# A change to a kernel

A Trainium2 kernel in raw Bass. Each change is traced through the code before it is run; then its result is given, and at the end why.

## The inputs

From the reference program:

~~~python
kernel_name = 'mk_adaln_d1_jaxref_r4_04c994'
~~~

The reference program's inputs, by name, type and shape:

~~~text
L0_attn_hidden_states: float32 [4, 512, 512]
L0_attn_Wq: float32 [512, 384]
L0_attn_Wk: float32 [512, 384]
L0_attn_Wv: float32 [512, 768]
L0_attn_Wa: float32 [512, 6]
L0_attn_Wb: float32 [512, 6]
L0_attn_Wg: float32 [512, 768]
L0_attn_Wo: float32 [768, 512]
L0_attn_conv_wq: float32 [384, 4]
L0_attn_conv_wk: float32 [384, 4]
L0_attn_conv_wv: float32 [768, 4]
L0_attn_A_log: float32 [6]
L0_attn_dt_bias: float32 [6]
L0_attn_norm_weight: float32 [128]
L0_ffn_w_gate: float32 [2048, 512]
L0_ffn_w_up: float32 [2048, 512]
L0_ffn_w_down: float32 [512, 2048]
L0_c: float32 [4, 512]
L0_wmod: float32 [512, 3072]
~~~

## The kernel

This version passes the check below. Parts that the changes do not touch are left out, as marked.

~~~python
# ... lines 1 to 3 stand in the diff
NB, SEQ, D, H, DK, DV, FF = 4, 512, 512, 6, 64, 128, 2048
NS = SEQ // 128
HEADS = [0, 2, 4, 1, 3, 5]
EPS = 1e-5
NT1 = 19
CONSTS = ["ident", "SG", "LE", "CH0", "CH1"]
def constants():
    i = np.arange(128)
    r, c = i[:, None], i[None, :]
# ... lines 13 to 44 left out
def build(nc, x, W1, cw, dtb, alog, nw, Wo, cT, wmod, wg, cst, out):
# ... lines 46 to 48 left out
    def at(off, shape, dt=f32):
        names[0] += 1
        n = 4
        for s in shape[1:]:
            n *= s
        assert off % 32 == 0 and off + n <= 229216, (off, n)
        return nc.alloc_sbuf_tensor_at(f"t{names[0]}", shape, dt, offset=off)
# ... lines 56 to 58 left out
        def new(self, shape, dt=f32):
            n = 4
            for s in shape[1:]:
                n *= s
            t = at(self.p, shape, dt)
            self.p += (n + 31) // 32 * 32
            return t
# ... lines 66 to 69 left out
    scrN = nc.dram_tensor("scrN", (NB, SEQ, D), f32).ap()
    M = Map(16384)
# ... lines 72 to 74 left out
    C = {n: cs[:, i * 128:(i + 1) * 128] for i, n in enumerate(CONSTS)}
# ... lines 76 to 81 left out
    ident = C["ident"]
# ... lines 83 to 85 left out
    modT = M.new([128, 4, 4, NB])
# ... lines 87 to 96 left out
    top = M.p
    A_ = Map(top)
    Hhi, Hlo = A_.new([128, NB, 4, SEQ], f32r), A_.new([128, NB, 4, SEQ], f32r)
# ... lines 100 to 109 left out
    P_at = [top - (4 - i) * 12288 for i in range(4)]
# ... lines 111 to 116 left out
    p_off = top - NS * 24 * 128 * 4
# ... lines 118 to 153 left out
    XB = [B_.new([128, D]) for _ in range(2)]
    Woh = B_.new([128, H, D], f32r)
    wol_off = B_.p
    Wot = B_.new([128, H, D])
    Wol = at(wol_off, [128, H, D], f32r)
    gaB = B_.new([128, 2, D])
    XN1 = [B_.new([128, D]) for _ in range(2)]
    YB = [B_.new([128, D]) for _ in range(2)]
    assert B_.p <= 229216, B_.p
# ... lines 163 to 190 stand in the diff
    def pair(i):
        return PSt[:, 2 * i:2 * i + 2, 0:384].rearrange("p a (m t) -> p a m t", m=3)
    def run(i):
# ... lines 194 to 200 stand in the diff
            sems[name] = nc.alloc_semaphore(name)
        return sems[name]
    def at_least(tok):
        return sem(tok[0]), tok[1]
    plan, count = [], {}
    def step(kind, **f):
        f["kind"] = kind
        plan.append(f)
        return f
    def tick(name, by=1):
        count[name] = count.get(name, 0) + by
        return name, count[name]
    def bc(ap, axis, shape):
        return ap.unsqueeze(axis).broadcast_to(shape)
    order = [s * 4 + b for b in range(4) for s in range(4)]
# ... lines 216 to 236 left out
    def release(i, tok):
        bank_free[i] = tok
    wh = {"n": 0, "ring": 4, "free": {}}
    def split_w(j):
        h = wh["n"] % wh["ring"]
        wh["n"] += 1
        step("split_w", j=j, h=h, free=wh["free"].get(h))
        tick("a_whi")
        tick("v_wlo")
        if j + 2 < NT1:
# ... lines 247 to 254 stand in the diff
        pairs["free"][p] = tok
    def k2_sum(half):
        p, free = take()
        step("k2", half=half, bank=4 + 2 * p, free=free)
        pfree(p, ("a_k2c", half + 1))
# ... lines 260 to 332 left out
    wh.update(n=1, ring=2, free={0: last_k, 1: last_k})
# ... lines 334 to 341 left out
        p, free = take()
# ... lines 343 to 395 left out
        for _ in range(4):
# ... lines 397 to 409 left out
        for _ in range(3):
# ... lines 411 to 413 left out
        for _ in range(3):
# ... lines 415 to 536 left out
        p, free = take()
        step(kind, u=u, p=p, free=free)
# ... lines 539 to 544 left out
    def slot_of(u):
        has_rec, has_prep, has_post, has_tail = u < 16, u < 15, 1 <= u <= 16, 2 <= u <= 17
        if has_prep:
            step("pr_exb", u=u + 1)
        if has_post:
            step("po_sq", u=u - 1)
        if has_tail:
            step("po_yg", u=u - 2)
        if has_rec:
            step("rec_x", u=u)
        if u < 14:
            step("load_u", u=u + 2)
        yield
        if has_post:
            step("po_ln", u=u - 1)
            step("po_os", u=u - 1)
        if has_prep:
            prep_1(u + 1)
        if has_rec:
            step("rec_d", u=u)
        yield
        if has_post:
            ringed("po_tr", u - 1, ("v_oz", u))
        if has_prep:
            prep_2(u + 1)
        if has_tail:
            step("po_stat", u=u - 2)
        if has_rec:
            step("rec_q", u=u)
            ringed("rec_s", u, ("v_s", u + 1))
            step("rec_o", u=u)
        if has_prep:
            step("rec_v", u=u + 1)
        yield
        if has_tail:
            step("po_xn", u=u - 2)
            if u < 16:
                step("load_xb", u=u)
        if has_post:
            ringed("po_wo", u - 1, ("v_yg", u))
        if u < 14:
            step("pr_gm", u=u + 2)
        if 1 <= u < 15:
            step("load_g", u=u + 1)
        yield
    def weave(*gens):
        gens = [g_ for g_ in gens if g_ is not None]
        while gens:
# ... lines 593 to 608 stand in the diff
    step("pr_gm", u=0)
    step("pr_exb", u=0)
    prep_1(0)
# ... lines 612 to 650 stand in the diff
        fs = []
        for jj in range(2):
            j = 2 * q + jj
            i1, i2 = gub["n"] % 4, (gub["n"] + 1) % 4
            gub["n"] += 2
            k = fcount["n"] % 4
            n = fcount["n"]
            fcount["n"] += 1
            step("gu_gate", j=j, b=b, bank=i1, free=gub["free"][i1], n=n)
            gub["free"][i1] = tick("a_si")
            for _ in range(each):
                next(nrm, None)
            step("gu_up", j=j, b=b, bank=i2, free=gub["free"][i2], n=n, f=k, ffree=f_free.get(k))
            gub["free"][i2] = tick("v_gf")
            for _ in range(each):
                next(nrm, None)
            fs.append((k, j, n))
# ... lines 668 to 677 stand in the diff
        if b == 3:
            for k, j, n in fs:
                gw_free[j % 4] = done
    gw_free = {}
# ... lines 682 to 706 stand in the diff
        return u // 4, u % 4
    def place(u):
# ... lines 709 to 726 left out
    def ho(t):
        return t[:, :, :].rearrange("p (a m) t -> p a (m t)", a=2)
# ... lines 729 to 737 stand in the diff
            for n in range(lo, hi):
                for b in range(2):
# ... lines 740 to 744 left out
        return list(vals.items())
    def sync(e):
        def load_x(n):
# ... lines 748 to 750 left out
            e.dma_start(X[n % 5][:, :], x[u % 4, (u // 4) * 128:(u // 4) * 128 + 128, :]).then_inc(sem(f"d_x{n % 5}"), 16)
# ... lines 752 to 760 left out
        for st in plan:
# ... lines 762 to 803 left out
                e.wait_ge(sem("v_gn"), 10)
                e.wait_ge(sem("v_turn"), 4)
# ... lines 806 to 821 left out
            elif kind == "load_u":
# ... lines 823 to 826 left out
                elif u >= 2:
                    e.wait_ge(sem("rec_x"), u - 1)
                    e.wait_ge(sem("pr_kq"), u - 1)
                    e.wait_ge(sem("v_prep"), u - 1)
                for tok in tiles_stored(u, 0, 9):
                    e.wait_ge(*at_least(tok))
# ... lines 833 to 836 left out
            elif kind == "load_g":
                u = st["u"]
                p, c = place(u)
                if u >= 2:
                    e.wait_ge(sem("v_oz"), u - 1)
                for tok in tiles_stored(u, 9, 15):
                    e.wait_ge(*at_least(tok))
# ... lines 844 to 854 left out
            elif kind == "load_xb":
                u = st["u"]
                p, c = place(u)
                if u >= 2:
                    e.wait_ge(sem("p_x1"), u - 1)
# ... lines 860 to 862 left out
            elif kind == "po_xn":
                u = st["u"]
                p, c = place(u)
                e.wait_ge(sem("p_x1"), u + 1)
                e.wait_ge(sem("v_xn1"), u + 1)
                for half in range(2):
                    rows = slice(64 * half, 64 * half + 64)
                    e.dma_start(scrN[2 * p + half, c * 64:c * 64 + 64, :],
                                XN1[u % 2][rows, :]).then_inc(sem(f"d_x1{u % 2}"), 16)
                    e.dma_start(scrX[2 * p + half, c * 64:c * 64 + 64, :],
                                YB[u % 2][rows, :]).then_inc(sem(f"d_x1{u % 2}"), 16)
            elif kind == "load_ff":
                e.wait_ge(*at_least(st["wait"]))
# ... lines 876 to 913 stand in the diff
        def mm(o, l, r_, start, stop):
            return e.matmul(o, l, r_, start=start, stop=stop, skip_group_check=True)
        def mm3(o, lh, ll, rh, rl, first, stop):
            mm(o, lh, rh, first, False)
            mm(o, ll, rh, False, False)
            return mm(o, lh, rl, False, stop)
        def tr(o, i, idn):
            return e.transpose(o, i, idn)
        for st in plan:
# ... lines 923 to 946 left out
                mm(bank(st["bank"])[0:4, :], fold, modn[:, r % 2, :], True, True).then_inc(sem("mod_fold"), 1)
            elif kind == "turn_x":
# ... lines 949 to 956 left out
                t.then_inc(sem("tr"), 1)
# ... lines 958 to 990 left out
            elif kind == "sums":
                bk = bank(4 + 2 * st["p"])
# ... lines 993 to 1009 left out
            elif kind == "inv_kk":
# ... lines 1011 to 1013 left out
                for m in range(3):
                    for half in range(2):
                        for par in range(2):
                            r_ = slice(64 * par, 64 * par + 64)
                            kk_ = kcols(u)[r_, m, 64 * half:64 * half + 64]
# ... lines 1019 to 1042 left out
            elif kind == "gate_pair":
                b = st["b"]
                e.wait_ge(sem("v_gn"), 10)
                if st["free"]:
                    e.wait_ge(*at_least(st["free"]))
                mm(bank(st["bank"]), selp[:, b * 128:(b + 1) * 128], gnat[:, 0, :], True, True).then_inc(sem("grow"), 1)
            elif kind == "gate_row":
# ... lines 1050 to 1055 stand in the diff
                s, w = unit(u)
                e.wait_ge(*at_least(st["free"]))
                e.wait_ge(sem("a_exb"), 2 * u + 2)
                for m in range(3):
                    tr(bank(4 + 2 * p)[:, m * 128:m * 128 + 128], EXb[:, m, :, :].rearrange("p a t -> p (a t)"), ident)
                for m in range(3):
                    t = tr(bank(5 + 2 * p)[:, m * 128:m * 128 + 128], kcols(u)[:, m, :], ident)
# ... lines 1063 to 1074 left out
            elif kind == "pr_kq":
# ... lines 1076 to 1087 left out
                t.then_inc(sem("pr_kq"), 1)
            elif kind == "rec_v":
                u = st["u"]
                if u:
                    e.wait_ge(sem("a_dl"), u)
# ... lines 1093 to 1102 left out
                e.wait_ge(sem("v_prep"), u + 1)
                if before(u):
                    e.wait_ge(sem("v_s"), before(u))
# ... lines 1106 to 1114 left out
            elif kind == "rec_d":
# ... lines 1116 to 1122 left out
                t.then_inc(sem("rec_d"), 1)
            elif kind == "rec_q":
                u = st["u"]
                pp = place(u)[0]
                if u:
                    e.wait_ge(sem("v_os"), u)
# ... lines 1129 to 1135 left out
            elif kind == "rec_s":
                u, p = st["u"], st["p"]
                e.wait_ge(*at_least(st["free"]))
                e.wait_ge(sem("a_dl"), u + 1)
# ... lines 1140 to 1146 left out
            elif kind == "rec_o":
# ... lines 1148 to 1153 left out
                t.then_inc(sem("rec_o"), 1)
            elif kind == "po_tr":
                u, p = st["u"], st["p"]
                e.wait_ge(*at_least(st["free"]))
                e.wait_ge(sem("v_os"), u + 1)
# ... lines 1159 to 1161 left out
            elif kind == "po_wo":
# ... lines 1163 to 1166 left out
                    e.wait_ge(sem("p_wo"), 3)
                for h_ in range(6):
# ... lines 1169 to 1191 stand in the diff
                w_ = j % 4
                n = 0 if kind == "gu_gate" else 1
# ... lines 1194 to 1200 stand in the diff
                            k == 0, k == 3)
# ... lines 1202 to 1209 stand in the diff
                for n, (k, j, _) in enumerate(st["fs"]):
                    t = mm3(bank(st["bank"]), FH[k][:, tk], FL[k][:, tk], Ghi[j % 4][:, 2, :], Glo[j % 4][:, 2, :],
                            n == 0, n == 1)
                t.then_inc(sem("down"), 1)
    def scalar(e):
        def act(o, i, f, **kw):
            return e.activation(o, i, f, **kw)
# ... lines 1217 to 1220 left out
        def modulate(n, i_sh, i_sc, u, bk, dst, name):
            for k in range(4):
                t = act(dst[:, k, :], bank(bk)[:, k * 128:(k + 1) * 128], ACT.Identity,
                        scale=modT[:, i_sc, k, u % 4:u % 4 + 1], bias=modT[:, i_sh, k, u % 4:u % 4 + 1])
            t.then_inc(sem(name), 1)
        wait_s = {}
        e.preload_act_table_set("silu_and_others")
        for st in plan:
# ... lines 1229 to 1242 left out
            elif kind == "mod":
                b, k = st["b"], st["k"]
                i = 4 * b + k
                e.wait_ge(sem("tr"), 4 * b + 4)
                if i == 0:
                    e.wait_ge(sem("v_turn"), 2)
                if i >= 4:
                    e.wait_ge(sem("p_lo"), i - 3)
                act(HF[k][:, :], bank(4 + k), ACT.Identity, scale=modT[:, 1, k, b:b + 1],
                    bias=modT[:, 0, k, b:b + 1]).then_inc(sem("a_mod"), 1)
                e.wait_ge(sem("a_mod"), i + 1)
                act(Hhi[:, b, k, :], HF[k][:, :], ACT.Copy).then_inc(sem("a_hi"), 1)
# ... lines 1255 to 1301 left out
            elif kind == "k_silu":
                b = st["b"]
                kk_ = kbatch(b)
                e.wait_ge(sem("v_tap"), 9 * (b + 1))
                act(kk_, kk_, ACT.Silu).then_inc(sem("a_ksi"), 1)
            elif kind == "k2_square":
                g_ = st["g"]
# ... lines 1309 to 1316 left out
            elif kind == "k2":
# ... lines 1318 to 1320 left out
                act(kq[rows, :], bank(st["bank"])[rows, :], ACT.Copy).then_inc(sem("a_k2c"), 1)
# ... lines 1322 to 1339 left out
            elif kind == "inv_kk":
# ... lines 1341 to 1345 left out
                for c in range(2):
                    q = slice(64 * c + 32, 64 * c + 64)
                    act(Am[q, s, w * 6:w * 6 + 6, :], Ab[u % 2][q, :, 0:32], ACT.Copy).then_inc(sem("a_am"), 1)
            elif kind == "merge_a":
                u, p = st["u"], st["p"]
                e.wait_ge(sem("merge_a"), u + 1)
                for c in range(2):
                    q = slice(64 * c, 64 * c + 32)
                    act(evict(u)[q, :, :], PSt[q, 4 + 2 * p + c, 0:192].rearrange("p (h t) -> p h t", h=6),
                        ACT.Copy).then_inc(sem("a_mg"), 1)
# ... lines 1356 to 1361 left out
            elif kind == "gate_pair":
                b = st["b"]
                e.wait_ge(sem("grow"), b + 1)
                act(gaB[:, b, :], bank(st["bank"]), ACT.Copy).then_inc(sem("a_grow"), 1)
# ... lines 1366 to 1373 stand in the diff
                n = st["n"]
                w_, wh_ = Wot[:, 2 * n:2 * n + 2, :], Woh[:, 2 * n:2 * n + 2, :]
# ... lines 1376 to 1380 left out
                act(w_, w_, ACT.Copy, scale=nwt[:, 0:1]).then_inc(sem("a_wo"), 1)
                e.wait_ge(sem("a_wo"), 2 * n + 1)
                act(wh_, w_, ACT.Copy).then_inc(sem("a_wo"), 1)
            elif kind == "pr_exb":
# ... lines 1385 to 1390 left out
                for dst, src in ((EXb, EGR[:, u, :]), (EXq, EX[:, 0, u, :])):
                    act(dst[:, :, :, :], bc(src.rearrange("p (a m) -> p m a", a=2), 3, [128, 3, 2, 64]),
                        ACT.Copy).then_inc(sem("a_exb"), 1)
# ... lines 1394 to 1400 left out
            elif kind == "rec_d":
                u = st["u"]
                e.wait_ge(sem("rec_d"), u + 1)
                if u:
                    e.wait_ge(sem("rec_o"), u)
                act(heads(dl[:, :, :]), pair(0), ACT.Copy).then_inc(sem("a_dl"), 1)
            elif kind == "po_sq":
                u = st["u"]
                e.wait_ge(sem("rec_o"), u + 1)
# ... lines 1410 to 1412 left out
            elif kind == "po_ln":
                u = st["u"]
                e.wait_ge(sem("v_ms"), u + 1)
                if u:
                    e.wait_ge(sem("v_os"), u)
# ... lines 1418 to 1420 left out
            elif kind == "po_tr":
                u = st["u"]
                e.wait_ge(sem("v_oz"), u + 1)
                if u:
                    e.wait_ge(sem("po_wo"), u)
                act(OZh[:, :, :], OZ[:, :, :], ACT.Copy).then_inc(sem("a_ozh"), 1)
            elif kind == "po_stat":
                u = st["u"]
                e.wait_ge(sem("v_paggr"), u + 1)
                stat(u, u, "a_p")
            elif kind == "split_ff":
# ... lines 1432 to 1478 stand in the diff
        def tt(o, a, b, op):
            return e.tensor_tensor(o, a, b, op)
        def ts(o, a, s1, s2, o1, o2):
            if s2 is None:
                return e.tensor_scalar(o, a, s1, None, o1)
            return e.tensor_scalar(o, a, s1, s2, o1, o2)
# ... lines 1485 to 1491 left out
        for st in plan:
# ... lines 1493 to 1496 left out
            elif kind == "norm":
                n = st["n"]
                if 2 <= n:
# ... lines 1500 to 1502 left out
                    if i >= 4:
                        e.wait_ge(sem("tr"), i - 3)
                    ts(XN[i % 4][:, :], X[i % 5][:, :], mv[:, u, 0:1], rs[:, u:u + 1], ALU.subtract,
                       ALU.mult).then_inc(sem("v_xn"), 1)
                if n < 16:
                    e.wait_ge(sem(f"d_x{n % 5}"), 16 * (n // 5 + 1))
# ... lines 1509 to 1517 left out
                e.tensor_copy(modn[:, r % 2, :], bank(st["bank"])).then_inc(sem("v_mod"), 1)
            elif kind == "mod_turn":
                e.wait_ge(sem("turn"), st["n"] + 1)
                dst = modT[:, st["dst"], :, :].rearrange("p k b -> p (k b)")
                if st["dst"] % 2:
                    ts(dst, bank(st["bank"])[:, 0:16], 1.0, None, ALU.add, None).then_inc(sem("v_turn"), 1)
                else:
                    e.tensor_copy(dst, bank(st["bank"])[:, 0:16]).then_inc(sem("v_turn"), 1)
# ... lines 1526 to 1531 left out
                    e.wait_ge(sem("v_gn"), 5)
                ts(sgn[:, :], src, 0.0, 2.0, ALU.is_ge, ALU.mult).then_inc(sem("v_gn"), 1)
                e.wait_ge(sem("v_gn"), k + 1)
                ts(sgn[:, :], sgn[:, :], -1.0, None, ALU.add, None).then_inc(sem("v_gn"), 1)
                e.wait_ge(sem("v_gn"), k + 2)
                tt(gnat[:, n, :], src, sgn[:, :], ALU.mult).then_inc(sem("v_gn"), 1)
                e.wait_ge(sem("v_gn"), k + 3)
                ts(gnat[:, n, :], gnat[:, n, :], 0.25, None, ALU.max, None).then_inc(sem("v_gn"), 1)
                e.wait_ge(sem("v_gn"), k + 4)
                tt(gnat[:, n, :], gnat[:, n, :], sgn[:, :], ALU.mult).then_inc(sem("v_gn"), 1)
# ... lines 1542 to 1639 left out
                e.wait_ge(sem("v_gn"), 10)
                e.wait_ge(sem("v_turn"), 4)
# ... lines 1642 to 1699 left out
                tt(Kd[u % 2][:, :, :, :], bank(5 + 2 * p)[:, 0:384].rearrange("p (m a t) -> p m a t", m=3, a=2), decay, ALU.mult).then_inc(sem("v_kd"), 1)
# ... lines 1701 to 1705 left out
                   U[u % 2][:, 0:3, :].rearrange("p m t -> p (m t)"), ALU.mult).then_inc(sem("v_prep"), 1)
            elif kind == "pr_kq":
                u, p = st["u"], st["p"]
                e.wait_ge(sem("pr_kq"), u + 1)
                if u >= 2:
                    e.wait_ge(sem("v_ms"), u - 1)
# ... lines 1712 to 1716 left out
                    e.wait_ge(sem("rec_o"), u - 1)
# ... lines 1718 to 1729 left out
                    e.wait_ge(sem("rec_d"), u)
# ... lines 1731 to 1737 left out
                tt(heads(S[:, 6 * pp:6 * pp + 6, :]), heads(Sg[:, :, :]), pair(2 + p), ALU.add).then_inc(sem("v_s"), 1)
            elif kind == "po_sq":
# ... lines 1740 to 1743 left out
                e.tensor_reduce(ssq[:, u % 2, :], O2[:, :, :], mybir.AxisListType.X, ALU.add).then_inc(sem("v_red"), 1)
                e.wait_ge(sem("v_red"), u + 1)
                e.wait_ge(sem("v_qn"), u + 1)
                tt(ssq[:, u % 2, :], ssq[:, u % 2, :], QN[:, u % 2, :], ALU.add).then_inc(sem("v_ms"), 1)
            elif kind == "po_os":
# ... lines 1749 to 1752 left out
                tt(heads(OS[:, :, :]), pair(1), bc(rso[:, :].rearrange("p (a m) -> p a m", a=2), 3, [128, 2, 3, 128]),
                   ALU.mult).then_inc(sem("v_os"), 1)
            elif kind == "po_tr":
# ... lines 1756 to 1760 left out
                tt(OZ[:, :, :].rearrange("p h t -> p (h t)"), run(2 + p), UG[u % 2][:, :, :].rearrange("p h t -> p (h t)"),
                   ALU.mult).then_inc(sem("v_oz"), 1)
            elif kind == "po_wo":
                yg_at[st["u"]] = st["p"]
            elif kind == "po_yg":
                u = st["u"]
                e.wait_ge(sem("po_wo"), u + 1)
                if u == 0:
                    e.wait_ge(sem("a_grow"), 2)
                if u >= 2:
                    e.wait_ge(sem(f"d_x1{u % 2}"), 64 * (u // 2))
                tt(YB[u % 2][:, :], bank(4 + 2 * yg_at[u]), gaB[:, place(u)[0], :], ALU.mult).then_inc(sem("v_yg"), 1)
            elif kind == "po_stat":
                u = st["u"]
                e.wait_ge(sem("p_x1"), u + 1)
                stats(u, u % 2, YB[u % 2][:, :], u, "v_p")
            elif kind == "po_xn":
                u = st["u"]
                e.wait_ge(sem("a_p"), 2 * u + 2)
                if u >= 2:
                    e.wait_ge(sem(f"d_x1{u % 2}"), 64 * (u // 2))
                ts(XN1[u % 2][:, :], YB[u % 2][:, :], mv[:, u, 0:1], rs[:, u:u + 1], ALU.subtract,
                   ALU.mult).then_inc(sem("v_xn1"), 1)
            elif kind == "split_ff":
                j = st["j"]
                if st.get("free"):
                    e.wait_ge(*at_least(st["free"]))
# ... lines 1788 to 1827 stand in the diff
                e.wait_ge(sem("a_si"), n + 1)
                if n:
                    e.wait_ge(sem("v_fl"), n)
# ... lines 1831 to 1858 stand in the diff
            if newest:
                e.wait_ge(*at_least(newest[0]))
        def signal(ins, name):
            done[name] = done.get(name, 0) + 1
            newest[:] = [(name, done[name])]
            ins.then_inc(sem(name), 1)
        for st in plan:
# ... lines 1866 to 1871 left out
            elif kind == "inv_gm":
                u = st["u"]
                if u == 0:
                    e.wait_ge(sem("v_g"), 1)
                    e.wait_ge(sem("tr"), 16)
# ... lines 1877 to 1914 left out
            elif kind == "pr_gm":
# ... lines 1916 to 1925 left out
                if u:
                    e.wait_ge(sem("pr_kq"), u)
                in_order()
                signal(e.tensor_tensor(Q2[:, :, :], U[u % 2][:, 0:3, :], U[u % 2][:, 0:3, :], ALU.mult), "p_q2")
            elif kind == "rec_x":
                u = st["u"]
                pp = place(u)[0]
                if before(u):
                    e.wait_ge(sem("v_s"), before(u))
                else:
                    e.wait_ge(sem("p_zero"), 1)
                if u:
                    e.wait_ge(sem("v_s"), u)
# ... lines 1939 to 1943 left out
            elif kind == "po_tr":
                u = st["u"]
                e.wait_ge(sem("a_ozh"), u + 1)
                if u:
                    e.wait_ge(sem("po_wo"), u)
                in_order()
                signal(e.tensor_tensor(OZl[:, :, :], OZ[:, :, :], OZh[:, :, :].bitcast(f32), ALU.subtract), "p_ozl")
            elif kind == "po_yg":
                u = st["u"]
                e.wait_ge(sem("v_yg"), u + 1)
# ... lines 1954 to 1982 stand in the diff
        def _(e):
            sync(e)
# ... lines 1985 to 1998 left out
def kernel(**inputs):
# ... lines 2000 to 2013 left out
    down = v["L0_ffn_w_down"].T.reshape(16, 128, 1, D)
# ... lines 2015 to 2037 left out
~~~

## The check

Each version is built for the chip and then run in the instruction-level simulator with its race detector on. The run must end, and the outputs must be finite and agree with the reference within bounds. A version can fail by a data race, a semaphore race, a deadlock, NaN or inf, wrong values, a read of memory that it has not written, or a refusal by the build. The simulator fills memory that was never written with NaN and refuses most reads of bytes that still belong to an earlier tile. The race detector takes semaphore waits and drains, with what follows from them, as order. Queue order serves between TensorE's matmuls and transposes, except in the row-tile case below; on another engine it does not order a compute instruction's write after an earlier compute instruction's read, whatever the distance. It also counts as data races, when nothing orders them, two engines on one PSUM bank and 32-partition quadrant, reads included; two matmuls from different row tiles of one tiling mode into one bank and quadrant; and two Pool instructions in which different Q7 cores both read or both write the same 16 partitions, the cores being counted from each operand's start partition. A wait on an engine's compute instruction covers its earlier compute instructions. Most reads of SBUF or PSUM bytes last written under another tensor's name are refused, padding included.

## Change 1, to the kernel above

~~~diff
--- before.py
+++ after.py
@@ -1,3 +1,4 @@
+import itertools
 import numpy as np
 import concourse.bass as bass
 from concourse import mybir
@@ -163,28 +164,37 @@
     yb_off = B_.p - 8192
     c0 = Map(p_off - 3 * NB * SEQ * 4)
     SI = [c0.new([128, 512]) for _ in range(2)]
-    gbB = c0.new([128, NB, D])
-    XC = [c0.new([128, D]) for _ in range(2)]
-    yacc2 = c0.new([128, 4, D])
-    assert c0.p <= p_off
+    GF = c0.new([128, 512])
+    hf_off = c0.p
+    HF2 = [c0.new([128, 4, 128]) for _ in range(2)]
+    f_off = [c0.p + i * 2048 for i in range(7)]
+    assert f_off[6] + 2048 <= p_off
     c0 = Map(p_off)
     Graw = c0.new([128, 3, 512])
-    Gb = [c0.new([128, 3, 512], f32r) for _ in range(3)]
-    yacc = at(c0.p, [128, 12, D])
-    assert c0.p + 12 * 2048 <= top
+    Gb = [c0.new([128, 3, 512], f32r) for _ in range(4)]
+    f_off.append(c0.p)
+    y1_off = [c0.p + 2048, c0.p + 4096]
+    c0.p = P_at[3]
+    YA0 = [c0.new([128, D]) for _ in range(4)]
+    y1_off += [c0.p, c0.p + 2048]
+    assert c0.p + 4096 <= top
+    FH = [at(o_, [128, 512], f32r) for o_ in f_off[0:4]]
+    FL = [at(o_, [128, 512], f32r) for o_ in f_off[4:8]]
+    YA1 = [at(o_, [128, D]) for o_ in y1_off]
     c0 = Map(a_after_h)
-    hfc_off = c0.p
-    HFC = [c0.new([128, 4, 128]) for _ in range(2)]
-    XC += [at(hfc_off + i * 2048, [128, D]) for i in range(2)]
-    FH = [c0.new([128, 512], f32r) for _ in range(4)]
-    FL = [c0.new([128, 512], f32r) for _ in range(4)]
-    GF = c0.new([128, 512])
-    Gb += [c0.new([128, 3, 512], f32r) for _ in range(5)]
+    Gb += [c0.new([128, 3, 512], f32r) for _ in range(4)]
+    YA = YA0 + YA1 + [c0.new([128, D]) for _ in range(8)]
+    gbB = c0.new([128, NB, D])
+    XC = [at(hf_off + i * 2048, [128, D]) for i in range(2)] + [c0.new([128, D]) for _ in range(2)]
     assert c0.p <= 229216, c0.p
     Ghi, Glo = [Gb[0], Gb[2], Gb[4], Gb[6]], [Gb[1], Gb[3], Gb[5], Gb[7]]
-    XF = [yacc[:, i, :] for i in range(6)]
-    def ya(u):
-        return yacc[:, u, :] if u < 12 else yacc2[:, u - 12, :]
+    CT = [(0, 0), (0, 1), (0, 2), (1, 0), (1, 1), (0, 3), (1, 2), (1, 3)]
+    CT += [(2, 0), (2, 1), (2, 2), (3, 0), (3, 1), (3, 2), (2, 3), (3, 3)]
+    XF = [at(f_off[n], [128, D]) for n in range(8)]
+    x2_off = [top + 24576, top + 26624, top + 28672, P_at[3]]
+    XF += [at(x2_off[s_] if b_ == 2 else y1_off[s_], [128, D]) for b_, s_ in CT[8:]]
+    def ya(b, s):
+        return YA[4 * b + s][:, :]
     PSt = nc.alloc_psum_tensor("ps", [128, 8, 512], f32)
     def bank(i):
         return PSt[:, i, :]
@@ -194,7 +204,6 @@
         return PSt[:, 2 * i:2 * i + 2, :].rearrange("p a t -> p (a t)")[:, 0:768]
     def heads(t):
         return t.rearrange("p (a m) t -> p a m t", a=2)
-    HF0 = [at(top + 8192 + i * 2048, [128, 4, 128]) for i in range(2)]
     sems = {}
     def sem(name):
         if name not in sems:
@@ -247,8 +256,9 @@
             step("load_w", j=j + 2)
         return h
     pairs = {"n": 0, "free": [("a_mod", 16), ("a_mod", 16)]}
+    last_pair = None
     def take():
-        p = pairs["n"] % 2
+        p = pairs["n"] % 2 if last_pair is None else last_pair
         pairs["n"] += 1
         return p, pairs["free"][p]
     def pfree(p, tok):
@@ -593,16 +603,13 @@
             for g_ in list(gens):
                 if next(g_, "end") == "end":
                     gens.remove(g_)
-    def norm_step(first, total, n):
-        step("norm_c", n=n, first=first, total=total)
-    def first_norms():
-        for n in range(8):
-            norm_step(0, 4, n)
-            if n == 6:
-                for b in range(NB):
-                    p, free = take()
-                    step("gate_row", n=1, b=b, bank=4 + 2 * p, free=free)
-                    pfree(p, tick("a_grow"))
+    def norms():
+        for n in range(17):
+            if n < 16:
+                step("c_turn", n=n, bank=norm_bank + n % 2, free=norm_free if n < 2 else None)
+                step("c_mod", n=n, bank=norm_bank + n % 2)
+            if n:
+                step("c_split", n=n - 1)
             yield
     sb = setup_b()
     next(sb)
@@ -612,39 +619,32 @@
     step("pr_gm", u=1)
     prep_2(0)
     step("rec_v", u=0)
-    f_gen = None
+    nrm = None
     for u in range(18):
-        weave(slot_of(u), sb if u == 0 else None, f_gen, f_gen)
+        weave(slot_of(u), sb if u == 0 else None, *[itertools.islice(nrm, 4) if nrm else None for _ in range(2)])
         if u == 8:
             step("load_ff", j=0, wait=("rec_d", 9))
         if u == 10:
             step("split_ff", j=0)
             step("load_ff", j=1, wait=("v_glo", 1))
+        if u == 13:
+            step("split_ff", j=1)
+        if u == 14:
+            for n in (0, 1, 2, 3, 4, 6, 8, 9, 10, 11, 12):
+                step("load_xf", n=n)
         if u == 15:
-            for n in range(6):
+            for n in (5, 7, 13):
                 step("load_xf", n=n)
-            f_gen = first_norms()
-    pair_end = list(pairs["free"])
-    step("phase_c")
+            last_pair = pairs["n"] % 2
+            norm_bank, norm_free = 6 - 2 * last_pair, pairs["free"][1 - last_pair]
+            nrm = norms()
+    for n in (14, 15):
+        step("load_xf", n=n)
     step("table", set="silu_and_others")
-    low_c = [0, 1, 2, 3]
-    def norm_rest():
-        step("load_xc", n=6, r=0, wait=None)
-        step("load_xc", n=7, r=1, wait=None)
-        for n in range(16):
-            norm_step(4, 12, n)
-            if n >= 4:
-                low_c.append(n)
-            if n >= 3 and n + 5 < 16:
-                step("load_xc", n=n + 5, r=(n + 5) % 2, wait=("norm_tr", 4 + n))
-            yield
-    nrm = norm_rest()
-    next(nrm)
-    next(nrm)
-    step("split_ff", j=1)
     NG = 8
-    gub = {"n": 0, "free": {0: ("v_os", 16), 1: ("v_os", 16), 2: ("v_cmod", 2), 3: ("a_cmod", 2)}}
-    yb = {"n": 0, "ring": 2, "free": {0: pair_end, 1: pair_end}}
+    gub = {"n": 0, "free": {0: ("a_dl", 16), 1: ("a_dl", 16), 2: ("v_os", 16), 3: ("v_os", 16)}}
+    down_banks = [4 + 2 * last_pair, 5 + 2 * last_pair, norm_bank, norm_bank + 1]
+    yb = {"n": 0, "ring": 2, "free": [("v_yg", 16), ("v_yg", 16), ("v_cmod", 8), ("a_cmod", 8)]}
     fcount = {"n": 0}
     f_free = {}
     def gate_up(q, b, each):
@@ -668,10 +668,13 @@
         return fs
     def down(q, b, fs):
         for s in range(4):
+            if q == NG - 1:
+                step("load_xo", b=b, s=s)
+                step("out_pre", b=b, s=s)
             i = yb["n"] % yb["ring"]
             yb["n"] += 1
-            step("down", q=q, b=b, s=s, fs=fs, bank=4 + i, free=yb["free"][i])
-            yb["free"][i] = [tick("v_y")]
+            step("down", q=q, b=b, s=s, fs=fs, bank=down_banks[i], free=yb["free"][i])
+            yb["free"][i] = tick("v_y")
         done = ("down", count["v_y"])
         for k, j, n in fs:
             f_free[k] = done
@@ -682,25 +685,25 @@
     pend = None
     for q in range(NG):
         for b in range(4):
-            if q == 0 and b:
-                while 4 * b + 3 not in low_c:
-                    next(nrm)
-            fs = gate_up(q, b, 0 if q else 1 if b else 2)
+            fs = gate_up(q, b, 0 if q or b > 1 else 1)
+            if q == 0 and b == 1:
+                for _ in nrm:
+                    pass
             if pend is not None:
                 down(*pend)
             pend = (q, b, fs)
-            if q == NG - 1:
-                for s in range(4):
-                    step("load_xo", b=b, s=s)
             if b == 1 and q + 1 < NG:
                 for j in (2 * q + 2, 2 * q + 3):
                     step("load_ff", j=j, wait=("v_glo", j))
                     step("split_ff", j=j, free=gw_free.get(j % 4))
-            if q == 0 and b == 3:
-                for _ in nrm:
-                    pass
+            if q == 0 and b == 2:
                 yb.update(ring=4, n=2)
-                yb["free"].update({2: [("p_clo", 12)], 3: [("p_clo", 12)]})
+            if q == 1 and b == 2:
+                for i in range(4):
+                    y = yb["n"] % 4
+                    yb["n"] += 1
+                    step("gate_row", b=i, bank=down_banks[y], free=yb["free"][y])
+                    yb["free"][y] = tick("a_grow")
     down(*pend)
     step("end")
     def unit(u):
@@ -729,9 +732,23 @@
     def ff_ready(j):
         return "v_glo", j + 1
     def h_ready(b):
-        return ("v_clo", 4) if b == 0 else ("p_clo", 4 * b)
-    def xf_src(i):
-        return XF[i] if i < 6 else XC[i % 2][:, :]
+        last = max(n for n in range(16) if CT[n][0] == b)
+        return ("p_clo", last // 2 + 1), ("v_clo", (last + 1) // 2)
+    XG = [(0, 1, 2, 3, 4, 6), (8, 9, 10, 11, 12), (5, 7), (13,), (14, 15)]
+    def xf_group(n):
+        return [n in g_ for g_ in XG].index(True)
+    def xf_loaded(n):
+        i = xf_group(n)
+        return sem(f"d_x{i}"), 16 * ((15 - i) // 5 + 1 + len(XG[i]))
+    def all_posted(e):
+        e.wait_ge(sem("po_wo"), 16)
+        e.wait_ge(sem("p_x1"), 16)
+        e.wait_ge(sem("v_xn1"), 16)
+        for n in range(2):
+            e.wait_ge(sem(f"d_x1{n}"), 512)
+    def norm_out(n):
+        b, s = CT[n]
+        return Hhi[:, b, :, s * 128:s * 128 + 128], Hlo[:, b, :, s * 128:s * 128 + 128]
     def tiles_stored(u, lo, hi):
         vals = {}
         if u < 2:
@@ -876,38 +893,30 @@
                 e.dma_start(Graw[:, :, :], wg[st["j"]]).then_inc(sem("d_ff"), 16)
             elif kind == "load_xf":
                 n = st["n"]
-                v = order[n]
-                sv, bv = v // 4, v % 4
-                e.wait_ge(sem("rec_d"), 12)
-                e.wait_ge(sem("d_x10"), 64 * (2 * sv + bv // 2 + 1))
-                e.wait_ge(sem("d_x11"), 64 * (2 * sv + bv // 2 + 1))
-                e.dma_start(XF[n], scrN[bv, sv * 128:sv * 128 + 128, :]).then_inc(sem("d_xf"), 16)
-            elif kind == "phase_c":
-                e.wait_ge(sem("po_wo"), 16)
-                e.wait_ge(sem("norm_tr"), 2)
-                e.wait_ge(sem("a_p"), 32)
-                e.wait_ge(sem("v_yg"), 16)
-                e.wait_ge(sem("p_x1"), 16)
-                for n in range(2):
-                    e.wait_ge(sem(f"d_x1{n}"), 512)
-            elif kind == "load_xc":
-                n = st["n"]
-                if st["wait"]:
-                    e.wait_ge(*at_least(st["wait"]))
-                e.dma_start(XC[n % 2][:, :], scrN[order[n] % 4, order[n] // 4 * 128:order[n] // 4 * 128 + 128, :]).then_inc(sem(f"d_xc{n % 2}"), 16)
+                b, s = CT[n]
+                if n == 0:
+                    e.wait_ge(sem("pr_kq"), 16)
+                    e.wait_ge(sem("v_kd"), 16)
+                    e.wait_ge(sem("rec_d"), 12)
+                if n == 13:
+                    e.wait_ge(sem("rec_d"), 16)
+                for c in range(2):
+                    e.wait_ge(sem(f"d_x1{c}"), 64 * (2 * s + b // 2 + 1))
+                e.dma_start(XF[n][:, :], scrN[b, s * 128:s * 128 + 128, :]).then_inc(
+                    sem(f"d_x{xf_group(n)}"), 16)
             elif kind == "load_xo":
                 k = 4 * st["b"] + st["s"]
                 i = k % 4
                 if k >= 4:
                     e.wait_ge(sem("out_x"), k - 3)
                 else:
-                    e.wait_ge(sem("p_clo"), 12)
+                    e.wait_ge(sem("p_clo"), 8)
+                    e.wait_ge(sem("v_clo"), 8)
                 e.dma_start(XC[i][:, :], scrX[st["b"], st["s"] * 128:st["s"] * 128 + 128, :]).then_inc(sem(f"d_xc{i}"), 16)
             elif kind == "down" and st["q"] == NG - 1:
-                u = st["s"] * 4 + st["b"]
-                k = 4 * st["b"] + st["s"]
-                e.wait_ge(sem("out_x"), k + 1)
-                e.dma_start(out[st["b"], st["s"] * 128:(st["s"] + 1) * 128, :], ya(u)).then_inc(sem("d_out"), 16)
+                b, s = st["b"], st["s"]
+                e.wait_ge(sem("out_x"), 4 * b + s + 1)
+                e.dma_start(out[b, s * 128:(s + 1) * 128, :], ya(b, s)).then_inc(sem("d_out"), 16)
             elif kind == "end":
                 e.wait_ge(sem("d_out"), 256)
     def tensor(e):
@@ -1050,6 +1059,7 @@
                 b = st["b"]
                 if st["free"]:
                     e.wait_ge(*at_least(st["free"]))
+                e.wait_ge(sem("v_gn"), 10)
                 mm(bank(st["bank"]), sel[:, b * 128:(b + 1) * 128], gnat[:, 1, :], True, True).then_inc(sem("grow"), 1)
             elif kind == "pr_tr":
                 u, p = st["u"], st["p"]
@@ -1169,23 +1179,16 @@
                     t = mm3(bank(4 + 2 * p), OZh[:, h_, :], OZl[:, h_, :], Woh[:, h_, :], Wol[:, h_, :], h_ == 0,
                             h_ == 5)
                 t.then_inc(sem("po_wo"), 1)
-            elif kind == "norm_c" and st["n"] >= 2 and st["n"] - 2 < st["total"]:
-                i = st["first"] + st["n"] - 2
-                if i < 6:
-                    e.wait_ge(sem("d_xf"), 96)
+            elif kind == "c_turn":
+                n = st["n"]
+                e.wait_ge(*xf_loaded(n))
+                if n < 2:
+                    e.wait_ge(*at_least(st["free"]))
                 else:
-                    e.wait_ge(sem(f"d_xc{i % 2}"), 16 * ((i - 6) // 2 + 1))
-                if i < 2:
-                    e.wait_ge(sem("v_os"), 16)
-                elif i in (4, 5):
-                    for tok in pair_end:
-                        e.wait_ge(*at_least(tok))
-                else:
-                    e.wait_ge(sem("v_cmod" if i % 2 == 0 else "a_cmod"), i // 2)
-                bk = (2 if i < 4 else 6) + i % 2
+                    e.wait_ge(sem("a_cmod" if n % 2 else "v_cmod"), n // 2)
                 for k in range(4):
                     kk_ = slice(k * 128, (k + 1) * 128)
-                    t = tr(bank(bk)[:, kk_], xf_src(i)[:, kk_], ident)
+                    t = tr(bank(st["bank"])[:, kk_], XF[n][:, kk_], ident)
                 t.then_inc(sem("norm_tr"), 1)
             elif kind in ("gu_gate", "gu_up"):
                 j, b = st["j"], st["b"]
@@ -1194,7 +1197,8 @@
                 e.wait_ge(*at_least(st["free"]))
                 if n == 0:
                     e.wait_ge(*at_least(ff_ready(j)))
-                    e.wait_ge(*at_least(h_ready(b)))
+                    for tok in h_ready(b):
+                        e.wait_ge(*at_least(tok))
                 for k in range(4):
                     kk_ = slice(k * 128, (k + 1) * 128)
                     t = mm3(bank(st["bank"]), Ghi[w_][:, n, kk_], Glo[w_][:, n, kk_], Hhi[:, b, k, :], Hlo[:, b, k, :],
@@ -1202,8 +1206,7 @@
                 t.then_inc(sem(kind), 1)
             elif kind == "down":
                 s = st["s"]
-                for tok in st["free"]:
-                    e.wait_ge(*at_least(tok))
+                e.wait_ge(*at_least(st["free"]))
                 if s == 0:
                     e.wait_ge(sem("v_fl"), st["fs"][1][2] + 1)
                 tk = slice(s * 128, (s + 1) * 128)
@@ -1366,8 +1369,7 @@
             elif kind == "gate_row":
                 b = st["b"]
                 if b == 0:
-                    e.wait_ge(sem("rec_o"), 16)
-                    e.wait_ge(sem("v_prep"), 16)
+                    all_posted(e)
                 e.wait_ge(sem("grow"), 2 + b + 1)
                 act(gbB[:, b, :], bank(st["bank"]), ACT.Copy).then_inc(sem("a_grow"), 1)
             elif kind == "split_wo":
@@ -1432,47 +1434,48 @@
                 j = st["j"]
                 if st.get("free"):
                     e.wait_ge(*at_least(st["free"]))
+                if j < 2:
+                    e.wait_ge(sem("rec_d"), (8, 12)[j])
+                elif j == 2:
+                    all_posted(e)
                 e.wait_ge(sem("d_ff"), 16 * (j + 1))
                 act(Ghi[j % 4][:, :, :], Graw[:, :, :], ACT.Copy).then_inc(sem("a_ghi"), 1)
-            elif kind == "phase_c":
-                e.wait_ge(sem("po_wo"), 16)
-                e.wait_ge(sem("norm_tr"), 2)
-                e.wait_ge(sem("v_yg"), 16)
-                e.wait_ge(sem("v_paggr"), 16)
-                e.wait_ge(sem("p_x1"), 16)
-                for n in range(2):
-                    e.wait_ge(sem(f"d_x1{n}"), 512)
-            elif kind == "norm_c" and st["n"] >= 3 and st["n"] - 3 < st["total"]:
-                i = st["first"] + st["n"] - 3
-                u = order[i]
-                hf = HF0[i % 2] if i < 4 else HFC[i % 2]
-                c = (u // 4) * 128
-                if i == 0:
+            elif kind == "c_mod" and st["n"] % 2:
+                n = st["n"]
+                b = CT[n][0]
+                e.wait_ge(sem("norm_tr"), n + 1)
+                if n == 1:
                     e.wait_ge(sem("v_turn"), 4)
+                    e.wait_ge(sem("v_kd"), 16)
+                else:
+                    e.wait_ge(sem("v_clo"), n // 2)
+                modulate(n, 2, 3, b, st["bank"], HF2[n % 2], "a_cmod")
+            elif kind == "c_split":
+                n = st["n"]
+                if n == 0:
                     e.wait_ge(sem("rec_o"), 16)
                     e.wait_ge(sem("v_s"), 16)
-                    e.wait_ge(sem("v_prep"), 16)
-                if i % 2:
-                    e.wait_ge(sem("norm_tr"), i + 1)
-                    if 2 <= i < 4:
-                        e.wait_ge(sem("v_clo"), i - 1)
-                    elif i >= 6:
-                        e.wait_ge(sem("p_clo"), i - 5)
-                    modulate(i, 2, 3, u, (2 if i < 4 else 6) + i % 2, hf, "a_cmod")
-                    e.wait_ge(sem("a_cmod"), i // 2 + 1)
-                else:
-                    e.wait_ge(sem("v_cmod"), i // 2 + 1)
-                act(Hhi[:, u % 4, :, c:c + 128], hf[:, :, :], ACT.Copy).then_inc(sem("a_chi"), 1)
+                elif n == 8:
+                    e.wait_ge(sem("v_oz"), 16)
+                    e.wait_ge(sem("v_ms"), 16)
+                elif n == 11:
+                    e.wait_ge(sem("norm_tr"), 11)
+                e.wait_ge(sem("a_cmod" if n % 2 else "v_cmod"), n // 2 + 1)
+                act(norm_out(n)[0], HF2[n % 2][:, :, :], ACT.Copy).then_inc(sem("a_chi"), 1)
             elif kind == "gu_gate":
                 n = st["n"]
                 e.wait_ge(sem("gu_gate"), n + 1)
                 if n >= 2:
                     e.wait_ge(sem("v_gf"), n - 1)
+                else:
+                    e.wait_ge(sem("v_kd"), 16)
                 act(SI[n % 2][:, :], bank(st["bank"]), ACT.Silu).then_inc(sem("a_si"), 1)
             elif kind == "gu_up":
                 n = st["n"]
                 if st["ffree"]:
                     e.wait_ge(*at_least(st["ffree"]))
+                else:
+                    e.wait_ge(sem("norm_tr"), 8)
                 e.wait_ge(sem("v_gf"), n + 1)
                 act(FH[st["f"]][:, :], GF[:, :], ACT.Copy).then_inc(sem("a_fh"), 1)
     def vector(e):
@@ -1788,40 +1791,24 @@
                 e.wait_ge(sem("a_ghi"), j + 1)
                 tt(Glo[j % 4][:, :, :], Graw[:, :, :], Ghi[j % 4][:, :, :].bitcast(f32),
                    ALU.subtract).then_inc(sem("v_glo"), 1)
-            elif kind == "phase_c":
-                e.wait_ge(sem("po_wo"), 16)
-                e.wait_ge(sem("norm_tr"), 2)
-                e.wait_ge(sem("a_p"), 32)
-                e.wait_ge(sem("p_x1"), 16)
-                for n in range(2):
-                    e.wait_ge(sem(f"d_x1{n}"), 512)
-            elif kind == "norm_c":
+            elif kind == "c_split" and st["n"] % 2:
                 n = st["n"]
-                if n >= 4 and st["first"] == 0:
-                    i = n - 4
-                    u = order[i]
-                    c = (u // 4) * 128
-                    e.wait_ge(sem("a_chi"), i + 1)
-                    tt(Hlo[:, u % 4, :, c:c + 128], HF0[i % 2][:, :, :], Hhi[:, u % 4, :, c:c + 128].bitcast(f32),
-                       ALU.subtract).then_inc(sem("v_clo"), 1)
-                if n >= 3 and n - 3 < st["total"] and n % 2:
-                    i = st["first"] + n - 3
-                    u = order[i]
-                    hf = HF0[i % 2] if i < 4 else HFC[i % 2]
-                    if i == 0:
-                        e.wait_ge(sem("v_turn"), 4)
-                        e.wait_ge(sem("rec_o"), 16)
-                        e.wait_ge(sem("v_s"), 16)
-                    elif i == 2:
-                        e.wait_ge(sem("v_clo"), 1)
-                    elif i >= 6:
-                        e.wait_ge(sem("p_clo"), i - 5)
-                    e.wait_ge(sem("norm_tr"), i + 1)
-                    bk = (2 if i < 4 else 6) + i % 2
-                    for k in range(4):
-                        t = ts(hf[:, k, :], bank(bk)[:, k * 128:(k + 1) * 128], modT[:, 3, k, u % 4:u % 4 + 1],
-                               modT[:, 2, k, u % 4:u % 4 + 1], ALU.mult, ALU.add)
-                    t.then_inc(sem("v_cmod"), 1)
+                hi, lo = norm_out(n)
+                e.wait_ge(sem("a_chi"), n + 1)
+                tt(lo, HF2[n % 2][:, :, :], hi.bitcast(f32), ALU.subtract).then_inc(sem("v_clo"), 1)
+            elif kind == "c_mod" and st["n"] % 2 == 0:
+                n = st["n"]
+                b = CT[n][0]
+                e.wait_ge(sem("norm_tr"), n + 1)
+                if n == 0:
+                    e.wait_ge(sem("v_turn"), 4)
+                    e.wait_ge(sem("v_kd"), 16)
+                else:
+                    e.wait_ge(sem("p_clo"), n // 2)
+                for k in range(4):
+                    t = ts(HF2[n % 2][:, k, :], bank(st["bank"])[:, k * 128:(k + 1) * 128], modT[:, 3, k, b:b + 1],
+                           modT[:, 2, k, b:b + 1], ALU.mult, ALU.add)
+                t.then_inc(sem("v_cmod"), 1)
             elif kind == "gu_up":
                 n = st["n"]
                 e.wait_ge(sem("gu_up"), n + 1)
@@ -1831,28 +1818,30 @@
                 tt(GF[:, :], bank(st["bank"]), SI[n % 2][:, :], ALU.mult).then_inc(sem("v_gf"), 1)
                 if st["ffree"]:
                     e.wait_ge(*at_least(st["ffree"]))
+                else:
+                    e.wait_ge(sem("norm_tr"), 8)
                 e.wait_ge(sem("a_fh"), n + 1)
                 tt(FL[st["f"]][:, :], GF[:, :], FH[st["f"]][:, :].bitcast(f32), ALU.subtract).then_inc(sem("v_fl"), 1)
             elif kind == "down":
                 q, b, s = st["q"], st["b"], st["s"]
-                u = s * 4 + b
-                e.wait_ge(sem("down"), 16 * q + 4 * b + s + 1)
+                k = 4 * b + s
+                e.wait_ge(sem("down"), 16 * q + k + 1)
                 if q == 0:
-                    if b == 0 and s == 0:
-                        e.wait_ge(sem("norm_tr"), 6)
-                    e.tensor_copy(ya(u), bank(st["bank"])).then_inc(sem("v_y"), 1)
+                    if k == 0:
+                        e.wait_ge(sem("rec_d"), 16)
+                    elif k == 4:
+                        e.wait_ge(sem("norm_tr"), 16)
+                    elif k == 8:
+                        all_posted(e)
+                    e.tensor_copy(ya(b, s), bank(st["bank"])).then_inc(sem("v_y"), 1)
+                elif q < NG - 1:
+                    e.wait_ge(sem("v_y"), 16 * (q - 1) + k + 1)
+                    tt(ya(b, s), bank(st["bank"]), ya(b, s), ALU.add).then_inc(sem("v_y"), 1)
                 else:
-                    e.wait_ge(sem("v_y"), 16 * (q - 1) + 4 * b + s + 1)
-                    tt(ya(u), bank(st["bank"]), ya(u), ALU.add).then_inc(sem("v_y"), 1)
-                if q == NG - 1:
-                    k = 4 * b + s
+                    e.wait_ge(sem("p_out"), 2 * k + 2)
+                    tt(XC[k % 4][:, :], bank(st["bank"]), gbB[:, b, :], ALU.mult).then_inc(sem("v_y"), 1)
                     e.wait_ge(sem("v_y"), 16 * q + k + 1)
-                    tt(ya(u), ya(u), gbB[:, b, :], ALU.mult).then_inc(sem("v_yo"), 1)
-                    if u == 15:
-                        e.wait_ge(sem("v_yo"), 16)
-                        e.wait_ge(sem("out_x"), 15)
-                        e.wait_ge(sem(f"d_xc{k % 4}"), 16 * (k // 4 + 1) + (80 if k % 4 < 2 else 0))
-                        tt(ya(u), ya(u), XC[k % 4][:, :], ALU.add).then_inc(sem("out_x"), 1)
+                    tt(ya(b, s), ya(b, s), XC[k % 4][:, :], ALU.add).then_inc(sem("out_x"), 1)
     def gpsimd(e):
         done, newest = {}, []
         def in_order():
@@ -1954,29 +1943,23 @@
                 e.wait_ge(sem(f"d_xb{u % 2}"), 32 * (u // 2 + 1))
                 in_order()
                 signal(e.tensor_tensor(YB[u % 2][:, :], YB[u % 2][:, :], XB[u % 2][:, :], ALU.add), "p_x1")
-            elif kind == "phase_c":
-                e.wait_ge(sem("po_wo"), 16)
-                e.wait_ge(sem("norm_tr"), 2)
-                e.wait_ge(sem("a_p"), 32)
-                e.wait_ge(sem("v_yg"), 16)
-                for n in range(2):
-                    e.wait_ge(sem(f"d_x1{n}"), 512)
-            elif kind == "norm_c" and st["n"] >= 4 and st["first"]:
-                i = st["first"] + st["n"] - 4
-                u = order[i]
-                c = (u // 4) * 128
-                e.wait_ge(sem("a_chi"), i + 1)
+            elif kind == "c_split" and st["n"] % 2 == 0:
+                n = st["n"]
+                hi, lo = norm_out(n)
+                e.wait_ge(sem("a_chi"), n + 1)
                 in_order()
-                signal(e.tensor_tensor(Hlo[:, u % 4, :, c:c + 128], HFC[i % 2][:, :, :],
-                                Hhi[:, u % 4, :, c:c + 128].bitcast(f32), ALU.subtract), "p_clo")
-            elif kind == "down" and st["q"] == NG - 1:
+                signal(e.tensor_tensor(lo, HF2[n % 2][:, :, :], hi.bitcast(f32), ALU.subtract), "p_clo")
+            elif kind == "out_pre":
                 b, s = st["b"], st["s"]
-                u, k = s * 4 + b, 4 * b + s
-                if u < 15:
-                    e.wait_ge(sem("v_yo"), k + 1)
-                    e.wait_ge(sem(f"d_xc{k % 4}"), 16 * (k // 4 + 1) + (80 if k % 4 < 2 else 0))
-                    in_order()
-                    signal(e.tensor_tensor(ya(u), ya(u), XC[k % 4][:, :], ALU.add), "out_x")
+                k = 4 * b + s
+                e.wait_ge(sem("v_y"), 16 * (NG - 2) + k + 1)
+                if k == 0:
+                    e.wait_ge(sem("a_grow"), 6)
+                in_order()
+                signal(e.tensor_tensor(ya(b, s), ya(b, s), gbB[:, b, :], ALU.mult), "p_out")
+                e.wait_ge(sem(f"d_xc{k % 4}"), 16 * (k // 4 + 1))
+                in_order()
+                signal(e.tensor_tensor(ya(b, s), ya(b, s), XC[k % 4][:, :], ALU.add), "p_out")
     final = {"proj": n_proj, "merge_b": 16, "a_cout": count["a_cout"], "a_mg": count["a_mg"], "v_mg": count["v_mg"]}
     with nc.Block() as block:
         @block.sync
~~~

### Trace

1. Hunks in order.
- `itertools` import.
- SBUF map: SI, GF, HF2, XF, FH, FL, YA, gbB and XC are placed anew over the kcols and P regions, Hhi and the space past H.
- HF0 is dropped; `take()` gains `last_pair`.
- `norms()` replaces the old norm steps (c_turn, c_mod, c_split). `load_xf` covers 16 tiles on semaphores d_x0 to d_x4.
- gub and yb tokens, `down_banks`, a late gate_row, and load_xo/out_pre inside `down`.
- `h_ready`, `xf_loaded`, `all_posted`, `norm_out`.
- Engine bodies for sync, tensor, scalar, vector and gpsimd; the phase_c waits are removed.

2. Space. From `p_off - 24576`: SI 4096, GF 2048 and HF2 4096 make 10240. Seven 2048-byte slots add 14336, which is 24576 exactly, so `f_off[6] + 2048 <= p_off` holds with equality. From p_off: Graw and four Gb end at 30720. f_off[7] is 30720 and y1_off[0:2] are 32768 and 34816, ending at 36864 = P_at[3]. YA0 takes 8192 and two y1 slots 4096, ending at top. Past `a_after_h`: 24576 + 16384 + 8192 + 4096 = 53248. The old list was 4096 + 16384 + 2048 + 30720 = 53248, so that assert is unchanged.

3. Does the generator supply all 17 steps? `nrm` is set after slot 15. Each weave of slots 16 and 17 runs two islices of 4 over one generator, 8 steps per slot, so n = 0..15 are emitted by slot 17. `gate_up(0, 0, 1)` draws n = 16, which is c_split 15. Nothing is lost, because islice stops without an extra draw.

4. Are the loads reachable? From `2*s + b//2 + 1`, tile (b,s) needs unit 4s + 2(b//2) + 1. The first list has s at most 2, so its largest wait is 64*6 = 384 (units 10, 11), stored by slot 13. n = 5, 7 wait for 448 (units 12, 13), stored in slots 14 and 15. n = 13 is (3,2) at 384. n = 14, 15 need 512, and both steps follow slot 17's `po_xn` of unit 15. The waits pr_kq 16, v_kd 16 and rec_d 16 belong to slots 14 and 15 and need no later sync step. c_turn 14 comes after unit 15's `po_wo` on TensorE, so it does not hold that unit's store back.

5. Can reuse of d_x0..d_x4 mix increments? Old loads per index are (15-i)//5+1 = 4, 3, 3, 3, 3. With group sizes 6, 5, 2, 1, 2 the waits are 160, 128, 80, 64, 80, each a full total. The Trainium skill's page "DMA: Bandwidth & Descriptors" says only the full count means all data has landed when transfers share a semaphore; these are full counts. For d_x10 at 384, unit 12's stores could add in advance, but `po_yg` of unit 12 waits 64*6 before the YB write that feeds them.

6. PSUM. Slot 15's last take is po_wo 14, so the other pair's token is v_yg 15; vector issues it in slot 16's first segment, before c_mod 0. Slot 16's po_tr and po_wo both use `last_pair`, chained by v_s 16 and v_oz 16. c_turn n ≥ 2 waits v_cmod or a_cmod n//2; for n = 2 that is v_cmod 1, from n = 0. Down banks 0 and 1 of the ring start on v_yg 16. Ring entries 2 and 3 start after batch 1, on v_cmod 8 and a_cmod 8. Gate banks 0, 1 wait a_dl 16, the printed reader of pair(0); banks 2, 3 wait v_os 16.

7. HF2 and H. HF2[0] at n = 2 waits p_clo 1, which waited a_chi 1, so both readers are done. HF2[1] at n = 3 waits v_clo 1. `h_ready`: b=0, last 5, (3,3); b=1, last 7, (4,4); b=2, last 14, (8,7); b=3, last 15, (8,8). Each matches its count of even and odd tiles. Plan order gives c_mod 1, c_split 0, c_mod 2, c_split 1 with every producer earlier, so no cycle appears.

8. Aliases.
- XF[8..10] sit at top+24576, inside Hhi of b=3. c_split 11 is the first b=3 write and waits norm_tr 11, so turns 0..10 have read.
- FH and FL cover XF[0..7]; the first writes wait norm_tr 8.
- XF[14] shares YA0[0]. Vector's k=0 has only rec_d 16 beside `down` 1. Does turn 14 still read there? It precedes the first down on TensorE, and a wait on down covers it.
- XF[11, 12, 13, 15] share YA1; norm_tr 16 guards k=4.
- YA[8..] and gbB wait all_posted; Ghi[2] does too.

9. Early weights: Gb0 and Gb1 span slots s=0,1 and wait rec_d 8. Gb2 and Gb3 reach into s=2 and wait rec_d 12. y1_off[0:2] and f_off[7] are in s=2, loaded after rec_d 12; XF[13] in s=3 waits rec_d 16. What phase B keeps at top+8192..16384 and top+24576 is in left-out lines; the waits there are pr_kq, v_kd, rec_d for the load and rec_o, v_s, v_oz, v_ms for the writes. Dropped v_prep 16 is covered, since TensorE waits v_prep before rec_v, ahead of rec_o.

10. gate_row at q=1, b=2: each of four banks waits its own v_y and hands on a_grow 3..6. Scalar waits grow 3..6, after two gate pairs. The placement of gnat and sel is left out; both were read late before as well.

11. Tail. out_pre k waits v_y 96+k+1, then d_xc 16*(k//4+1); the old +80 went with load_xc. GpSimd makes ya*gate + x in SBUF only, p_out 2 per k. Vector waits 2k+2, overwrites XC with bank*gate, waits v_y 112+k+1, adds, and raises out_x. load_xo k waits out_x k-3, the previous user of that XC. The first four wait p_clo 8 and v_clo 8, which free HF2 under XC[0,1]; sync already waited for 512 on both stores. Algebra: (sum of q<7)*g + x + last*g is the same result. The sync order load 0, out 0, load 1 only serialises.

12. Every printed access closes. The riskiest new one is XF[8..10] inside Hhi, closed for the later write by norm_tr 11; its earlier owner stays unseen. The forecast is a pass, with a race in the unseen phase B layout as the leftover risk.

Verdict before the run: it passes the check (chance of passing: 80 in 100).

### Result

The version passed the check.

## Why change 1 passed

A near version failed with a semaphore race:

~~~text
SemaphoreRace: PE (I-5354) waits for semaphore $100 d_x0 >= 80, which can be met by SP (I-832) (incremented it to 80) and also by SP (I-856) (incremented it to 96): on hardware the wait may pass after either.
~~~

From that version to this one:

~~~diff
--- before.py
+++ after.py
@@ -192,5 +192,6 @@
     CT += [(2, 0), (2, 1), (2, 2), (3, 0), (3, 1), (3, 2), (2, 3), (3, 3)]
     XF = [at(f_off[n], [128, D]) for n in range(8)]
-    XF += [at(top + 24576 + 2048 * s_ if b_ == 2 else y1_off[s_], [128, D]) for b_, s_ in CT[8:]]
+    x2_off = [top + 24576, top + 26624, top + 28672, P_at[3]]
+    XF += [at(x2_off[s_] if b_ == 2 else y1_off[s_], [128, D]) for b_, s_ in CT[8:]]
     def ya(b, s):
         return YA[4 * b + s][:, :]
@@ -734,9 +735,10 @@
         last = max(n for n in range(16) if CT[n][0] == b)
         return ("p_clo", last // 2 + 1), ("v_clo", (last + 1) // 2)
-    xf_order = [0, 1, 2, 3, 4, 6, 8, 9, 10, 11, 12, 5, 7, 13, 14, 15]
+    XG = [(0, 1, 2, 3, 4, 6), (8, 9, 10, 11, 12), (5, 7), (13,), (14, 15)]
+    def xf_group(n):
+        return [n in g_ for g_ in XG].index(True)
     def xf_loaded(n):
-        name = n % 5
-        at_ = [i for i in xf_order if i % 5 == name].index(n) + 1
-        return sem(f"d_x{name}"), 16 * ((15 - name) // 5 + 1 + at_)
+        i = xf_group(n)
+        return sem(f"d_x{i}"), 16 * ((15 - i) // 5 + 1 + len(XG[i]))
     def all_posted(e):
         e.wait_ge(sem("po_wo"), 16)
@@ -901,5 +903,6 @@
                 for c in range(2):
                     e.wait_ge(sem(f"d_x1{c}"), 64 * (2 * s + b // 2 + 1))
-                e.dma_start(XF[n][:, :], scrN[b, s * 128:s * 128 + 128, :]).then_inc(sem(f"d_x{n % 5}"), 16)
+                e.dma_start(XF[n][:, :], scrN[b, s * 128:s * 128 + 128, :]).then_inc(
+                    sem(f"d_x{xf_group(n)}"), 16)
             elif kind == "load_xo":
                 k = 4 * st["b"] + st["s"]
@@ -1457,5 +1460,5 @@
                     e.wait_ge(sem("v_ms"), 16)
                 elif n == 11:
-                    e.wait_ge(sem("norm_tr"), 15)
+                    e.wait_ge(sem("norm_tr"), 11)
                 e.wait_ge(sem("a_cmod" if n % 2 else "v_cmod"), n // 2 + 1)
                 act(norm_out(n)[0], HF2[n % 2][:, :, :], ACT.Copy).then_inc(sem("a_chi"), 1)
~~~

The riskiest place is the input of `c_turn`: sixteen `load_xf` transfers reuse `d_x0` to `d_x4`, with several in flight. The near version used `d_x{n % 5}` and counted each tile's place in `xf_order`. On `d_x0` the four older loads leave 64. Tile 0 brings 80, and tile 10, issued in the same burst, brings 96. `c_turn` 0 waited for 80, which tile 10's increments can meet while tile 0 is still landing. That is the message: SP I-832 reaching 80 and I-856 reaching 96.

This version groups the tiles in `XG` and waits for `16 * ((15 - i) // 5 + 1 + len(XG[i]))`, the semaphore's last value: 160, 128, 80, 64 and 80. No increment comes after those, so only the whole group meets the wait. The rule is in the message, and the Trainium skill's "DMA: Bandwidth & Descriptors" agrees: transfers sharing a semaphore can fill one another's count.

The other two differing edits go together: tile (2,3) moved to `P_at[3]`, out of the b=3 part of `Hhi`, so `norm_tr` 11 suffices for `c_split` 11. No separate run shows them.

The trace in hindsight. Step 5 decided it: old loads 4, 3, 3, 3, 3 plus groups of 6, 5, 2, 1, 2 give 160, 128, 80, 64, 80, all final values. Step 12 nevertheless named the `Hhi` alias the riskiest access.

Step 1 is false in listing `SI` among the tiles placed anew: its line and the line `c0 = Map(p_off - 3 * NB * SEQ * 4)` before it are unchanged, so it keeps its place.

Step 9 is false in "Gb2 and Gb3 reach into s=2": `Gb2` occupies p_off+18432 to 24576, inside s=1; only `Gb3`, 24576 to 30720, lies in s=2. The rec_d 12 wait stays sufficient.

Step 9's placing of the `v_prep` wait "before rec_v" is a guess, since lines are left out between that header and the wait. Steps 9 and 10 also rested on the unprinted phase B layout and `gnat`/`sel` placement; the pass settles both for the simulator, not the chip.

To carry over. When several DMAs in flight are regrouped onto a few reused semaphores, check that each wait equals the total after every transfer on that semaphore, earlier uses included, that is ordered neither after the wait nor after the increments the wait counts, and not one transfer's place in issue order.
